# A change to a kernel

A Trainium2 kernel in raw Bass. Each change is traced through the code before it is run; then its result is given, and at the end why.

## The inputs

From the reference program:

~~~python
kernel_name = 'mk_decoder_postln_d1_seqx_r8_5c6ec9'
~~~

The reference program's inputs, by name, type and shape:

~~~text
x: float32 [16, 64, 256]
ctx_1024: float32 [16, 64, 128]
L0_attn_Wq: float32 [256, 256]
L0_attn_Wk: float32 [256, 256]
L0_attn_Wv: float32 [256, 256]
L0_attn_Wo: float32 [256, 256]
L0_attn_Wbeta: float32 [256, 16]
L0_attn_ln_w: float32 [16, 16]
L0_attn_ln_b: float32 [16, 16]
L0_attn_Wg1: float32 [256, 16]
L0_attn_Wg2: float32 [16, 256]
L0_attn_norm_w: float32 [256]
L0_xattn_Wq: float32 [256, 2048]
L0_xattn_Wk: float32 [128, 2048]
L0_xattn_Wv: float32 [128, 2048]
L0_xattn_Wo: float32 [2048, 256]
L0_xattn_gq: float32 [128]
L0_xattn_gk: float32 [128]
L0_ffn_w_gate_up: float32 [1408, 256]
L0_ffn_w_down: float32 [256, 704]
~~~

## The kernel

This version passes the check below. Parts that the changes do not touch are left out, as marked.

~~~python
from contextlib import ExitStack
import concourse.bass as bass
from concourse import mybir
F32 = mybir.dt.float32
BF16 = mybir.dt.bfloat16
ALU = mybir.AluOpType
ACT = mybir.ActivationFunctionType
AX = mybir.AxisListType
P = 128
B, T, D = 16, 64, 256
H, DH, C = 16, 16, 16
NCH = T // C
KT = D // P
XH, XD, CD = 16, 128, 128
FF = 704
NT = B * T // P
CW = KT * B * C
G = KT * B
NW1 = 2 * FF // P
NK2 = (FF + P - 1) // P
FFL = FF - (NK2 - 1) * P
FP = FF // 2
# ... lines 23 to 28 stand in the diff
    with stack:
        slab_words = 53200
        stack.enter_context(nc.sbuf_tensor("slab", [P, slab_words], F32))
        base = nc.sbuf_base - slab_words * 4
        cursor = [0]
        at_of = {}
        def place(name, words, dtype=F32, parts=P, over=None):
            n = words if dtype == F32 else words * 2
            if over:
                at_of[name] = at_of[over]
                return nc.alloc_sbuf_tensor_at(name, [parts, n], dtype, offset=base + at_of[over] * 4)
            at_of[name] = cursor[0]
            t = nc.alloc_sbuf_tensor_at(name, [parts, n], dtype, offset=base + cursor[0] * 4)
            cursor[0] += (words + 7) // 8 * 8
            assert cursor[0] <= slab_words, (name, cursor[0])
            return t
        ident = place("ident", P)
        ident_b = place("ident_b", P // 2, BF16)
        ones = place("ones", P)
        mask_h = place("mask_h", 32)
        tri = place("tri", C)
        eps_t = place("eps_t", 8)
        mhalf = place("mhalf", 16)
        gqs = place("gqs", 8)
        gks = place("gks", 8)
        ctx2 = place("ctx2", B * CD)
        mvo = place("mvo", XH * D)
# ... lines 56 to 60 left out
        ogt = place("ogt", KT * B * T)
        kt_at = cursor[0]
        kt = place("kt", XH * B * T)
        after_kt = cursor[0]
        cursor[0] = kt_at
        w1n = place("w1n", NW1 * D)
        w1q = place("w1q", NW1 * D // 2, BF16)
        w2n = place("w2n", KT * FF)
        xwv = place("xwv", XH * XD)
        xwo = place("xwo", XH * D)
# ... lines 71 to 79 stand in the diff
        kq = place("kq", NCH * G * 2 * C)
        xn = place("xn", NT * D, over="kq")
        xwk = place("xwk", XH * XD)
        ctxt = place("ctxt", B * T)
        kraw = place("kraw", XH * XD)
        kss = place("kss", XH)
        krs = place("krs", XH)
        junk = place("junk", 2 * P, BF16)
        qbR = place("qbR", NCH * CW)
        sgR = place("sgR", NCH * CW)
        negeta = place("negeta", NCH * G)
        wR, bR, w2R, nwR = (place(n, KT * 32) for n in ("wR", "bR", "w2R", "nwR"))
        chain_at = cursor[0]
        kR = place("kR", NCH * CW)
        xt = place("xt", KT * B * T, over="kraw")
        tmp1 = place("tmp1", NCH * CW, over="ogt")
# ... lines 96 to 98 left out
        wg1 = place("wg1", KT * DH)
        wg2 = place("wg2", D, parts=DH)
        g1t = place("g1t", B * T, parts=DH)
        ss = place("ss", NCH * G)
        sd = place("sd", NCH * G)
        xwvt = place("xwvt", XH * CD, over="kraw")
        diag = place("diag", NW1 * P)
        w2q = place("w2q", KT * FF // 2, BF16)
        prelim_end = cursor[0]
        cursor[0] = chain_at
        khR, xc, sq, xh, gw = (place(n, CW) for n in ("khR", "xc", "sq", "xh", "gw"))
        gx = place("gx", CW, over="sq")
        dd = place("dd", CW, over="khR")
        uR = place("uR", CW, over="sq")
# ... lines 113 to 127 stand in the diff
        qtok = place("qtok", 2 * BANK)
        qt = place("qt", XH * P)
        rq = place("rq", XH)
        mx = place("mx", XH)
        sm = place("sm", XH)
        rsm = place("rsm", XH)
        pr = place("pr", 2 * XH * T)
        pt = place("pt", XH * T)
        cxp = place("cxp", XH * P)
# ... lines 137 to 156 left out
        ps = stack.enter_context(nc.psum_tensor("ps", [P, 8 * BANK], F32))
        def bank(n, w=BANK, at=0):
            return ps[:, n * BANK + at:n * BANK + at + w]
        sems = {}
        def sem(name):
            if name not in sems:
                sems[name] = stack.enter_context(nc.semaphore(name))
            return sems[name]
        def groups(ap, w):
            return ap.rearrange("p (g w) -> p g w", w=w)
        def spread(ap, n, w):
            return ap.rearrange("p (g o) -> p g o", o=1).broadcast_to([P, n, w])
        def per_feature(ap):
            return ap.rearrange("p (a o w) -> p a o w", o=1, w=32).broadcast_to([P, KT, B // 2, 32])
        def chunk4(ap):
            return ap.rearrange("p (a b w) -> p a b w", a=KT, w=32)
        def block_of(ap):
# ... lines 174 to 179 stand in the diff
            jobs.append((kind, key, by))
        for n in range(4):
            job("xt", n, by="act" if n < 2 else "dve")
        for kind, by in (("k", "dve"), ("q", "act"), ("v", "dve"), ("beta", "act")):
            for hh in range(KT):
                for half in range(2):
                    job(kind, hh, half, by=by)
# ... lines 187 to 191 left out
        for n in range(2):
            job("ctxt", n, by="act")
# ... lines 194 to 204 left out
        index_of = {(k, key): n for n, (k, key, _) in enumerate(jobs)}
# ... lines 206 to 209 left out
        for i in range(-1, NT + 2):
            if 0 <= i - 1 < NT:
                turns += [("cp", i - 1, n, "act") for n in range(4)]
            if 0 <= i - 2 < NT:
                turns += [("xqt", i - 2, 0, "act")] + [("gu", i - 2, n, "dve") for n in range(4)]
            if 0 <= i + 1 < NT:
                turns += [("wo", i + 1, 0, "dve")]
            if 0 <= i - 1 < NT:
                turns += [("y", i - 1, 0, "dve")]
            if 0 <= i - 2 < NT:
                turns += [("hqt", i - 2, 0, "act"), ("down", i - 2, 0, "dve")]
            if 0 <= i + 1 < NT:
                turns += [("x1t", i + 1, 0, "act")]
        turn_of = {t[:3]: n for n, t in enumerate(turns)}
        def turn_emptied(kind, i, n=0):
            at = turn_of[(kind, i, n)]
            by = turns[at][3]
            return sem("turn_" + by), sum(1 for t in turns[:at + 1] if t[3] == by)
        tps = []
        for i in range(NT + 1):
            if i >= 1:
                tps += [("pt", i - 1, 0), ("pt", i - 1, 1)]
# ... lines 232 to 237 stand in the diff
            def load(dst, src, name):
                sp.dma_start(dst, src).then_inc(sem("ld_" + name), 16)
            def load_x():
# ... lines 241 to 246 left out
                load(t[:, :].rearrange("p (k n) -> p k n", k=KT), w.rearrange("(k p) n -> p k n", p=P), name)
            load(wg2[:, :], Wg2, "wg")
            load(w1n[:, :].rearrange("p (k n) -> p k n", n=D), w1_in.rearrange("(k p) n -> p k n", p=P), "w1")
# ... lines 250 to 259 stand in the diff
                sp.wait_ge(sem("x3_ready"), i + 1)
                sp.dma_start(o[i * P:(i + 1) * P, :], x3[:, (i % 2) * D:(i % 2 + 1) * D]).then_inc(sem("stored%d" % (i % 2)), 16)
            sp.wait_ge(sem("stored0"), 16 * (NT // 2))
            sp.wait_ge(sem("stored1"), 16 * (NT // 2))
        @block.tensor
        def _(pe):
            mm = nc.tensor.matmul
            def wait(pair):
                pe.wait_ge(*pair)
            def open_job(kind, *key):
                n = index_of[(kind, key)]
# ... lines 271 to 273 left out
            def done(ins):
                ins.then_inc(sem("job_done"), 1)
            pe.wait_ge(sem("consts"), 3)
            for n in range(4):
# ... lines 278 to 281 left out
                for t in range(4):
                    i = half * 4 + t
                    last = nc.tensor.transpose(bank(bk, P, t * P), xn[:, i * D + kt_ * P:i * D + (kt_ + 1) * P], ident[:, :])
                done(last)
# ... lines 286 to 334 left out
            for n in range(3):
                bk = open_job("s1", n)
                w = min(BANK, NW1 * P - n * BANK)
                last = mm(bank(bk, w), ones[:, :], diag[:, n * BANK:n * BANK + w], start=True, stop=True)
                done(last)
# ... lines 340 to 342 left out
            done(mm(bank(bk, D), ones[:, :], diag[:, 0:D], start=True, stop=True))
            pe.wait_ge(sem("w1q_ready"), 1)
            for n in range(4):
                k, part = n // 2, n % 2
                bk = open_job("w1t", n)
                o = bank(bk).bitcast(BF16)
                lo, hi = (0, 6) if part == 0 else (6, NW1)
                for t in range(lo, hi):
                    last = nc.tensor.transpose(o[:, (t - lo) * P:(t - lo + 1) * P], w1q[:, t * D + k * P:t * D + (k + 1) * P], ident_b[:, :])
                done(last)
            pe.wait_ge(sem("w2q_ready"), 1)
            for n in range(2):
                bk = open_job("w2t", n)
                o = bank(bk).bitcast(BF16)
                for t in range(3):
                    k = n * 3 + t
                    w = P if k < NK2 - 1 else FFL
                    for r in range(KT):
# ... lines 361 to 436 stand in the diff
                    wait(turn_emptied(*turns[at - 2][:3]))
                return 6 + at % 2
            def turn_done(ins):
                ins.then_inc(sem("turn_done"), 1)
            def q_quarter(i, qn):
                n = 4 * i + qn
                if qn == 0:
# ... lines 444 to 448 left out
                for k in range(KT):
                    last = mm(bank(n % 2), x1t[:, (i % 2) * D + k * P:(i % 2) * D + (k + 1) * P],
                              xwq[:, k * XH * XD + qn * BANK:k * XH * XD + (qn + 1) * BANK], start=k == 0, stop=k == KT - 1)
# ... lines 452 to 457 left out
            def q_transpose(i, n):
                pe.wait_ge(sem("q_evac"), 4 * i + n + 1)
                bk = open_tp("qt", i, n)
                for t in range(4):
                    last = nc.tensor.transpose(bank(bk, P, t * P), qtok[:, (n % 2) * BANK + t * P:(n % 2) * BANK + (t + 1) * P], ident[:, :])
                last.then_inc(sem("tp_done"), 1)
            def p_transpose(i):
                pe.wait_ge(sem("p_ready"), i + 1)
                for n in range(2):
                    bk = open_tp("pt", i, n)
                    for t in range(4):
                        col = (i % 2) * XH * T + (n * 4 + t) * P
# ... lines 470 to 503 left out
            def gate_up(i):
                wait(turn_emptied("xqt", i))
                for n in range(4):
                    bk = open_turn("gu", i, n)
                    col = (n % 2) * FF + (n // 2) * FP
# ... lines 509 to 512 left out
            def ffn_down(i):
# ... lines 514 to 522 left out
                for k in range(NK2):
                    w = P if k < NK2 - 1 else FFL
                    last = mm(bank(bk, D), hqt[0:w, k * P:(k + 1) * P], w2t[0:w, k * D:(k + 1) * D], start=k == 0, stop=k == NK2 - 1)
                turn_done(last)
            def ttt_out(i):
                bk = open_turn("wo", i)
                for k in range(KT):
                    last = mm(bank(bk, D), ogt[:, k * B * T + i * P:k * B * T + (i + 1) * P], wo[:, k * D:(k + 1) * D],
                              start=k == 0, stop=k == KT - 1)
                turn_done(last)
            def x1_transpose(i):
                pe.wait_ge(sem("x1_ready"), i + 1)
                bk = open_turn("x1t", i)
                for k in range(KT):
                    last = nc.tensor.transpose(bank(bk, P, k * P), xn[:, i * D + k * P:i * D + (k + 1) * P], ident[:, :])
# ... lines 538 to 544 stand in the diff
                    q_quarter(i, 0)
                    q_quarter(i, 1)
                if prev:
# ... lines 548 to 578 left out
        def _(act):
            A = nc.scalar.activation
# ... lines 581 to 613 left out
            A(sd[:, :], ss[:, :], ACT.Sqrt, bias=eps_t[:, 0:1], scale=1.0).then_inc(sem("k_root"), 1)
# ... lines 615 to 625 left out
            for hh in range(KT):
                for half in range(2):
                    bk = job_at("gate", hh, half)
                    emptied(A(chunk_halves(tmp1, hh, half), bank(bk).rearrange("p (c w) -> p c w", c=2), ACT.Sigmoid))
            for n in range(2):
                bk = job_at("ctxt", n)
                emptied(A(ctxt[:, n * BANK:(n + 1) * BANK], bank(bk), ACT.Copy))
            for n in range(4):
                bk = job_at("xwvt", n)
                emptied(A(xwvt[:, n * BANK:(n + 1) * BANK], bank(bk), ACT.Copy))
            for n in range(8):
                bk = job_at("mvo", n)
                emptied(A(mvo[:, n * BANK:(n + 1) * BANK], bank(bk), ACT.Copy))
            for n in range(3):
                bk = job_at("s1", n)
                w = min(BANK, NW1 * P - n * BANK)
                emptied(A(s1[:, n * BANK:n * BANK + w], bank(bk, w), ACT.Copy))
            bk = job_at("s2", 0)
            emptied(A(s2[:, :], bank(bk, D), ACT.Copy))
            for n in range(4):
                bk = job_at("w1t", n)
                k, part = n // 2, n % 2
                lo, hi = (0, 6) if part == 0 else (6, NW1)
                emptied(A(w1t[:, (k * NW1 + lo) * P:(k * NW1 + hi) * P], bank(bk).bitcast(BF16)[:, 0:(hi - lo) * P], ACT.Copy))
            bk = job_at("w2t", 0)
            emptied(A(w2t[:, 0:3 * D], bank(bk).bitcast(BF16)[:, 0:3 * D], ACT.Copy))
            bk = job_at("w2t", 1)
# ... lines 653 to 703 stand in the diff
                return 6 + at % 2
            def freed(ins):
                ins.then_inc(sem("turn_act"), 1)
            def q_quarter(i, qn):
                n = 4 * i + qn
# ... lines 709 to 711 left out
                if n >= 2:
                    j, m = (i, qn - 2) if qn >= 2 else (i - 1, qn + 2)
                    act.wait_ge(sem("tp_done"), tp_of[("qt", j, m)] + 1)
                if qn == 0 and i >= 1:
                    act.wait_ge(sem("rq_ready"), i)
                for t in range(4):
                    h = qn * 4 + t
                    A(qjunk[:, t * P:(t + 1) * P], bank(n % 2, P, t * P), ACT.Square, accum_out=qraw_ss[:, h:h + 1])
                A(qtok[:, (n % 2) * BANK:(n % 2 + 1) * BANK], bank(n % 2), ACT.Copy).then_inc(sem("q_evac"), 1)
            def tp_out(kind, i, n):
                at = tp_of[(kind, i, n)]
                act.wait_ge(sem("tp_done"), at + 1)
                if kind == "qt":
                    if n == 0 and i >= 1:
                        act.wait_ge(sem("sc_done"), i)
                    ins = A(qt[:, n * BANK:(n + 1) * BANK], bank(2 + at % 2), ACT.Copy, scale=gqs[:, 0:1])
                else:
                    ins = A(pt[:, n * BANK:(n + 1) * BANK], bank(2 + at % 2), ACT.Copy)
# ... lines 730 to 737 left out
            def exp_p(i):
                act.wait_ge(sem("z_ready"), i + 1)
                z = pr[:, (i % 2) * XH * T:(i % 2 + 1) * XH * T]
                A(z, z, ACT.Exp, scale=XD ** -0.5).then_inc(sem("e_ready"), 1)
# ... lines 742 to 788 left out
        def _(dve):
            V = nc.vector
            steps = [0]
            def step(ins):
                steps[0] += 1
                ins.then_inc(sem("dve_step"), 1)
                dve.wait_ge(sem("dve_step"), steps[0])
# ... lines 796 to 802 left out
            V.tensor_copy(wbrep[:, :].rearrange("p (g e) -> p g e", e=DH), spread(wbeta[:, :], KT * H, DH)).then_inc(sem("wbrep_ready"), 1)
# ... lines 804 to 811 left out
            V.tensor_reduce(mask_h[:, :], kb[:, 0:P].rearrange("p (j w) -> p w j", w=32), AX.X, ALU.add).then_inc(sem("masks"), 1)
            V.tensor_reduce(tri[:, :], kb[:, P:2 * P].rearrange("p (j w) -> p w j", w=C), AX.X, ALU.add).then_inc(sem("masks"), 1)
# ... lines 814 to 820 left out
            V.tensor_reduce(ss[:, :], groups(tmp1[:, :], DH), AX.X, ALU.add).then_inc(sem("k_sumsq"), 1)
# ... lines 822 to 828 left out
            V.tensor_tensor(groups(kR[:, :], DH), groups(kR[:, :], DH), spread(ss[:, :], NCH * G, DH), ALU.mult)\
# ... lines 830 to 837 left out
            step(V.tensor_scalar(negeta[:, :].rearrange("p (g o) -> p g o", o=1), groups(sgR[:, :], DH)[:, :, 0:1], -2.0, None, ALU.mult))
            dve.wait_ge(sem("prep_act"), emptied_by(index_of[("gate", (1, 1))])[1])
            V.transpose(sgR[:, :], tmp1[:, :]).then_inc(sem("g_rows"), 1)
            for name, src, n, w, q in (("w1", w1n, NW1, D, w1q), ("w2", w2n, KT, FF, w2q)):
                dve.wait_ge(sem("ld_" + name), 16)
                step(V.tensor_reduce(ss[:, 0:n], groups(src[:, 0:n * w], w), AX.X, ALU.max, apply_absolute_value=True))
                if name == "w2":
                    dve.wait_ge(sem("diag_ready"), 1)
                step(V.tensor_scalar(sd[:, 0:n], ss[:, 0:n], 1.0 / 127.0, Q_EPS, ALU.mult, ALU.max))
# ... lines 847 to 864 stand in the diff
                if c == 0:
                    dve.wait_ge(sem("p_rows"), 1)
                    step(V.tensor_reduce(m1[:, :], groups(pR[:, own], DH), AX.X, ALU.add))
                    step(V.tensor_scalar(rn[:, :], ne, TTT_EPS ** -0.5, None, ALU.mult))
                    step(V.scalar_tensor_tensor(out=groups(dd[:, :], DH), in0=spread(m1[:, :], G, DH), scalar=-1.0 / DH,
# ... lines 870 to 882 stand in the diff
                    step(V.tensor_tensor(groups(xh[:, :], DH), groups(xc[:, :], DH), spread(rs[:, :], G, DH), ALU.mult))
                    step(V.tensor_tensor(chunk4(gw[:, :]), chunk4(xh[:, :]), per_feature(w2R[:, :]), ALU.mult))
                    step(V.tensor_tensor(gw[:, :], gw[:, :], pR[:, own], ALU.add))
                    step(V.tensor_tensor(gx[:, :], gw[:, :], xh[:, :], ALU.mult))
                    V.tensor_reduce(m1[:, :], groups(gw[:, :], DH), AX.X, ALU.add)
                    step(V.tensor_reduce(m2[:, :], groups(gx[:, :], DH), AX.X, ALU.add))
                    V.tensor_tensor(rn[:, :], rs[:, :], ne, ALU.mult)
                    step(V.scalar_tensor_tensor(out=groups(dd[:, :], DH), in0=spread(m1[:, :], G, DH), scalar=-1.0 / DH,
                                                in1=groups(gw[:, :], DH), op0=ALU.mult, op1=ALU.add))
                    step(V.tensor_tensor(groups(gx[:, :], DH), groups(xh[:, :], DH), spread(m2[:, :], G, DH), ALU.mult))
# ... lines 893 to 927 stand in the diff
                dve.wait_ge(sem("og_final"), c + 1)
                o = ogt[:, :].rearrange("p (a b c s) -> p c a b s", a=KT, b=B, c=NCH)[:, c]
                ins = V.transpose(o, oR[:, :])
                ins.then_inc(sem("o_feat"), 1)
            kb_rows(0)
            a_masked(0)
            for c in range(NCH):
# ... lines 935 to 948 stand in the diff
            V.tensor_copy(junk[:, 0:1], ors[:, 0:1]).then_inc(sem("ttt_done"), 1)
            def turn(kind, i, n=0):
                at = turn_of[(kind, i, n)]
                dve.wait_ge(sem("turn_done"), at + 1)
                return 6 + at % 2
            def freed(ins, kind, i, n=0):
                ins.then_inc(sem("turn_dve"), 1)
                dve.wait_ge(*turn_emptied(kind, i, n))
# ... lines 957 to 963 left out
            def quantise(dst, src, scale_to):
                step(V.tensor_reduce(am[:, 0:1], src, AX.X, ALU.max, apply_absolute_value=True))
                step(V.tensor_scalar(scale_to, am[:, 0:1], 1.0 / 127.0, Q_EPS, ALU.mult, ALU.max))
                step(V.reciprocal(inv[:, 0:1], scale_to))
                step(V.tensor_scalar(dst[0], src, inv[:, 0:1], ROUND, ALU.mult, ALU.add))
                return V.tensor_scalar(dst[1], dst[0], ROUND, None, ALU.subtract)
            dve.wait_ge(sem("ld_x"), 64)
            for i in range(-1, NT + 2):
                cur, prev, last2, nxt = 0 <= i < NT, 0 <= i - 1 < NT, 0 <= i - 2 < NT, 0 <= i + 1 < NT
                if cur:
                    z = pr[:, (i % 2) * XH * T:(i % 2 + 1) * XH * T]
                    s = ps[:, 4 * BANK:6 * BANK]
# ... lines 976 to 979 left out
                    V.tensor_tensor(groups(z, T), groups(s, T), spread(mx[:, :], XH, T), ALU.subtract).then_inc(sem("s_read"), 1)
# ... lines 981 to 1024 left out
        def _(pool):
            GP = nc.gpsimd
            steps = [0]
            def step(ins):
                steps[0] += 1
                ins.then_inc(sem("pool_step"), 1)
                pool.wait_ge(sem("pool_step"), steps[0])
# ... lines 1032 to 1050 left out
            GP.memset(junk[:, 0:1], 0.0).then_inc(sem("mask_parts"), 1)
            pool.wait_ge(sem("ld_vec"), 16 * 12)
            GP.tensor_tensor(w2R[:, :], wR[:, :], wR[:, :], ALU.mult).then_inc(sem("consts"), 1)
            def k_blocks(c):
                if c >= 1:
                    pool.wait_ge(sem("a_done"), c)
                    pool.wait_ge(sem("kbr_ready"), c)
# ... lines 1058 to 1062 left out
            for c in range(NCH):
                own = slice(c * CW, (c + 1) * CW)
                if c == 0:
                    pool.wait_ge(sem("prep_dve"), sum(1 for j in jobs if j[2] == "dve"))
                step(GP.tensor_tensor(pR[:, own], kR[:, own], pR[:, own], ALU.subtract))
                step(GP.tensor_tensor(chunk4(pR[:, own]), chunk4(pR[:, own]), per_feature(bR[:, :]), ALU.add))
                ins = GP.tensor_tensor(chunk4(pR[:, own]), chunk4(pR[:, own]), per_feature(wR[:, :]), ALU.mult)
                if c == NCH - 1:
# ... lines 1071 to 1074 left out
            GP.tensor_tensor(groups(w1n[:, :], D), groups(w1n[:, :], D), spread(ss[:, 64:64 + NW1], NW1, D), ALU.mult)\
                .then_inc(sem("w1_scaled"), 1)
            idb = ident[:, :].rearrange("p (o w) -> p o w", o=1)
            GP.tensor_tensor(groups(diag[:, :], P), idb.broadcast_to([P, NW1, P]), spread(sd[:, 0:NW1], NW1, P), ALU.mult)\
                .then_inc(sem("diag_ready"), 1)
            pool.wait_ge(sem("w2_scale"), 1)
            GP.tensor_tensor(groups(w2n[:, :], FF), groups(w2n[:, :], FF), spread(ss[:, 64:64 + KT], KT, FF), ALU.mult)\
                .then_inc(sem("w2_scaled"), 1)
            pool.wait_ge(sem("job_done"), index_of[("s1", (2,))] + 1)
            GP.tensor_tensor(groups(diag[:, 0:D], P), idb.broadcast_to([P, KT, P]), spread(sd[:, 0:KT], KT, P), ALU.mult)\
                .then_inc(sem("diag_ready"), 1)
            pool.wait_ge(sem("q_rows"), 1)
# ... lines 1087 to 1097 stand in the diff
                pool.wait_ge(sem("ors_ready"), 2 * c + 1)
                if c == 0:
                    pool.wait_ge(sem("g_rows"), 1)
                step(GP.tensor_tensor(groups(oR[:, :], DH), groups(oxc[:, :], DH), spread(ors[:, :], G, DH), ALU.mult))
                step(GP.tensor_tensor(chunk4(oR[:, :]), chunk4(oR[:, :]), per_feature(wR[:, :]), ALU.mult))
                step(GP.tensor_tensor(oR[:, :], oR[:, :], qbR[:, own], ALU.add))
                GP.tensor_tensor(oR[:, :], oR[:, :], sgR[:, own], ALU.mult).then_inc(sem("og_ready"), 1)
            def out_scaled(c):
                pool.wait_ge(sem("ors_ready"), 2 * c + 2)
# ... lines 1107 to 1118 stand in the diff
            out_scaled(NCH - 1)
            norms = [0]
            def inverse_root():
                norms[0] += 1
                pool.wait_ge(sem("var_ready"), norms[0])
                step(GP.tensor_scalar(rstd[:, 1:2], mv[:, 1:2], LN_EPS, None, ALU.add))
                GP.tensor_tensor(rstd[:, 0:1], rstd[:, 1:2], mhalf[:, 0:1], ALU.pow).then_inc(sem("rstd_ready"), 1)
            pool.wait_ge(sem("ttt_done"), 1)
            for i in range(-1, NT + 2):
                cur, prev, last2, nxt = 0 <= i < NT, 0 <= i - 1 < NT, 0 <= i - 2 < NT, 0 <= i + 1 < NT
                if cur:
                    z = pr[:, (i % 2) * XH * T:(i % 2 + 1) * XH * T]
                    pool.wait_ge(sem("q_evac"), 4 * i + 4)
                    step(GP.tensor_scalar(rq[:, :], qraw_ss[:, :], 1.0 / XD, RMS_EPS, ALU.mult, ALU.add))
                    GP.tensor_tensor(rq[:, :], rq[:, :], mhalf[:, :], ALU.pow).then_inc(sem("rq_ready"), 1)
                    pool.wait_ge(sem("rq_ready"), i + 1)
                    pool.wait_ge(sem("s_read"), i + 1)
                    GP.tensor_tensor(groups(z, T), groups(z, T), spread(rq[:, :], XH, T), ALU.mult).then_inc(sem("z_ready"), 1)
                    pool.wait_ge(sem("rsm_ready"), i + 1)
                    GP.tensor_tensor(groups(z, T), groups(z, T), spread(rsm[:, :], XH, T), ALU.mult).then_inc(sem("p_ready"), 1)
# ... lines 1139 to 1145 left out
def kernel(**inputs):
# ... lines 1147 to 1152 left out
    for name in _INS:
        a = _np.ascontiguousarray(inputs[name])
        arrays[f"in_{name}_dram"] = a
        args.append(nc.dram_tensor(f"in_{name}_dram", a.shape, _mybir.dt.from_np(a.dtype), kind="ExternalInput").ap())
    for i, (shape, dtype) in enumerate(_OUTS):
        dt = _mybir.dt.from_np(_np.dtype(dtype))
        args.append(nc.dram_tensor(f"out_{i}_dram", shape, dt, kind="ExternalOutput").ap())
# ... lines 1160 to 1163 left out
~~~

## The check

Each version is built for the chip and then run in the instruction-level simulator with its race detector on. The run must end, and the outputs must be finite and agree with the reference within bounds. A version can fail by a data race, a semaphore race, a deadlock, NaN or inf, wrong values, a read of memory that it has not written, or a refusal by the build. The simulator fills memory that was never written with NaN and refuses most reads of bytes that still belong to an earlier tile.

## Change 1, to the kernel above

~~~diff
--- before.py
+++ after.py
@@ -23,6 +23,9 @@
 ROUND = 12582912.0
 TTT_EPS, RMS_EPS, LN_EPS, Q_EPS = 1e-6, 1e-5, 1e-5, 1e-8
 BANK = 512
+GW = 2 * C + 32
+KEY_BANKS, KEY_LAG = 3, 3
+NKU = 4 * NT
 def decoder_block(nc, x, ctx_in, Wq, Wk, Wv, Wo, Wbeta, ln_w, ln_b, Wg1, Wg2, norm_w,
                   XWq, XWk, XWv, XWo, gq, gk, w1_in, w2_in, out):
     stack = ExitStack()
@@ -71,9 +74,7 @@
         assert cursor[0] <= kt_at + 6 * XH * P
         cursor[0] = kt_at + 6 * XH * P
         pR = place("pR", NCH * CW)
-        at2 = place("at2", 2 * CW)
-        oxc = place("oxc", CW)
-        osq = place("osq", CW)
+        ak = place("ak", G * (C + 32))
         assert cursor[0] <= after_kt
         cursor[0] = after_kt
         ttt_at = cursor[0]
@@ -113,15 +114,16 @@
         uT = place("uT", CW, over="xc")
         ubt = place("ubt", 2 * CW, over="xh")
         ub = place("ub", 2 * CW)
-        st2 = place("st2", 2 * 2 * CW)
+        st = place("st", 2 * CW)
+        sup = place("sup", CW)
         m1, m2, vs, sdc, rs, rn = (place(n, G) for n in ("m1", "m2", "vs", "sdc", "rs", "rn"))
-        oR = place("oR", CW)
+        qhR, oxc, osq, oR = (place(n, CW) for n in ("qhR", "oxc", "osq", "oR"))
         om, ovs, osd, ors = (place(n, G) for n in ("om", "ovs", "osd", "ors"))
         cursor[0] = max(cursor[0], prelim_end)
         kb = place("kb", 2 * CW)
-        kbr = place("kbr", 2 * CW)
         cursor[0] = ttt_at + NT * D
         xwq = place("xwq", KT * XH * XD)
+        assert cursor[0] <= at_of["xwk"] + XH * XD
         x1t = place("x1t", 2 * KT * P)
         qraw_ss = place("qss", XH)
         qjunk = place("qjunk", BANK)
@@ -174,6 +176,7 @@
             n = ap.shape[1]
             return ap.rearrange("p g (o s) -> p g o s", o=1).broadcast_to([P, n, 2, C])
         mask4 = mask_h[:, :].rearrange("p (o h s) -> p o h s", o=1, h=2).broadcast_to([P, G, 2, C])
+        mask_half = mask_h[:, :].rearrange("p (o h s) -> p o h s", o=1, h=2).broadcast_to([P, B, 2, C])
         kq_g = kq[:, :].rearrange("p (g t s) -> p t g s", t=2, s=C)
         jobs = []
         def job(kind, *key, by):
@@ -232,6 +235,13 @@
             if i < NT:
                 tps += [("qt", i, n) for n in range(4)]
         tp_of = {t: n for n, t in enumerate(tps)}
+        key_turns = []
+        for n in range(NKU + KEY_LAG):
+            if n < NKU:
+                key_turns.append(("project", n))
+            if n >= KEY_LAG:
+                key_turns.append(("transpose", n - KEY_LAG))
+        key_of = {t: n for n, t in enumerate(key_turns)}
         block = stack.enter_context(nc.Block())
         @block.sync
         def _(sp):
@@ -250,10 +260,9 @@
             load(w2n[:, :].rearrange("p (k n) -> p k n", n=FF), w2_in.rearrange("(k p) n -> p k n", p=P), "w2")
             load(xwo[:, :].rearrange("p (h n) -> p h n", n=D), XWo.rearrange("(h p) n -> p h n", p=XD), "xwo")
             load(wo[:, :].rearrange("p (k n) -> p k n", k=KT), Wo.rearrange("(k p) n -> p k n", p=P), "wo")
-            sp.wait_ge(sem("qh_done"), NCH)
+            sp.wait_ge(sem("mg_done"), 2 * NCH)
             load_x()
-            sp.wait_ge(sem("ttt_done"), 1)
-            sp.wait_ge(sem("kt_ready"), NT * 4)
+            sp.wait_ge(sem("key_done"), key_of[("project", NKU - 1)] + 1)
             load(xwq[:, :].rearrange("p (k n) -> p k n", k=KT), XWq.rearrange("(k p) n -> p k n", p=P), "xwq")
             o = out.rearrange("b t d -> (b t) d")
             for i in range(NT):
@@ -361,76 +370,75 @@
                         last = nc.tensor.transpose(o[0:w, (t * KT + r) * P:(t * KT + r + 1) * P],
                                                    w2q[:, r * FF + k * P:r * FF + k * P + w], ident_b[:, :])
                 done(last)
-            def k_project(i):
-                for qn in range(4):
-                    n = 4 * i + qn
-                    if n >= 1:
-                        pe.wait_ge(sem("k_evac"), n)
-                    mm(bank(6), ctxt[:, i * P:(i + 1) * P], xwk[:, qn * BANK:(qn + 1) * BANK], start=True, stop=True)\
-                        .then_inc(sem("k_done"), 1)
-            def k_transpose(i):
-                pe.wait_ge(sem("k_scaled"), i + 1)
-                for n in range(4):
-                    m = 4 * i + n
-                    if m >= 1:
-                        pe.wait_ge(sem("kt_ready"), m)
+            def key_bank(kind, n):
+                at = key_of[(kind, n)]
+                if at >= KEY_BANKS:
+                    pe.wait_ge(sem("key_emptied"), at - KEY_BANKS + 1)
+                return 5 + at % KEY_BANKS
+            def key_unit(n):
+                if n < NKU:
+                    i, qn = n // 4, n % 4
+                    bk = key_bank("project", n)
+                    mm(bank(bk), ctxt[:, i * P:(i + 1) * P], xwk[:, qn * BANK:(qn + 1) * BANK], start=True, stop=True)\
+                        .then_inc(sem("key_done"), 1)
+                m = n - KEY_LAG
+                if m >= 0:
+                    bk = key_bank("transpose", m)
+                    pe.wait_ge(sem("k_scaled"), m + 1)
                     for t in range(4):
-                        h = n * 4 + t
-                        last = nc.tensor.transpose(bank(7, P, t * P), kraw[:, h * XD:(h + 1) * XD], ident[:, :])
-                    last.then_inc(sem("kt_done"), 1)
-            def tiles():
-                for g in range(G):
+                        h = m % 4 * 4 + t
+                        last = nc.tensor.transpose(bank(bk, P, t * P), kraw[:, h * XD:(h + 1) * XD], ident[:, :])
+                    last.then_inc(sem("key_done"), 1)
+            def tiles(h):
+                for g in range(h * B, (h + 1) * B):
                     for j in range(4):
                         yield g, j, slice(32 * j, 32 * j + 32)
             def scores_ttt(c):
                 pe.wait_ge(sem("kb_ready"), c + 1)
-                for g, j, part in tiles():
-                    col = ((c * G + g) * 2 + 1) * C
-                    last = mm(ps[part, 4 * BANK + g * C:4 * BANK + (g + 1) * C], kb[part, g * 32:(g + 1) * 32],
-                              kq[part, col:col + C], start=True, stop=True)
+                if c >= 1:
+                    pe.wait_ge(sem("at_ready"), c)
+                for h in range(KT):
+                    for g, j, part in tiles(h):
+                        col = ((c * G + g) * 2 + 1) * C
+                        last = mm(ps[part, 4 * BANK + g * C:4 * BANK + (g + 1) * C], kb[part, g * 32:(g + 1) * 32],
+                                  kq[part, col:col + C], start=True, stop=True)
                 last.then_inc(sem("a_done"), 1)
-            def state_products(c):
-                pe.wait_ge(sem("s_ready"), c)
-                if c >= 2:
-                    pe.wait_ge(sem("qh_read"), c - 1)
-                for g, j, part in tiles():
-                    at = (c % 2) * 2 * BANK + g * 32
+            def state_products(c, h):
+                pe.wait_ge(sem("s_ready"), 2 * (c - 1) + h + 1)
+                for g, j, part in tiles(h):
                     col = (c * G + g) * 2 * C
-                    last = mm(ps[part, at:at + 32], st2[part, (c % 2) * 2 * CW + g * 32:(c % 2) * 2 * CW + (g + 1) * 32],
-                              kq[part, col:col + 32], start=g % B == 0, stop=False, skip_group_check=True)
+                    last = mm(ps[part, g * GW:g * GW + 2 * C], st[part, g * 32:(g + 1) * 32],
+                              kq[part, col:col + 2 * C], start=g % (BANK // GW) == 0, stop=False, skip_group_check=True)
                 last.then_inc(sem("kh_done"), 1)
-            def own_terms(c):
+            def own_terms(c, h):
                 pe.wait_ge(sem("at_ready"), c + 1)
-                for g, j, part in tiles():
-                    at = (c % 2) * 2 * BANK + g * 32 + C
-                    last = mm(ps[part, at:at + C], ub[part, g * 32:(g + 1) * 32],
-                              at2[part, (c % 2) * CW + g * C:(c % 2) * CW + (g + 1) * C],
-                              start=c == 0 and g % B == 0, stop=True, skip_group_check=True)
-                last.then_inc(sem("qh_done"), 1)
-            def state_update(c):
                 pe.wait_ge(sem("kbr_ready"), c + 1)
-                pe.wait_ge(sem("at_ready"), c + 1)
-                for g, j, part in tiles():
-                    at = 4 * BANK + g * 32
-                    last = mm(ps[part, at:at + 32], kbr[part, g * 32:(g + 1) * 32], ub[part, g * 32:(g + 1) * 32],
-                              start=True, stop=True)
-                last.then_inc(sem("st_done"), 1)
+                pe.wait_ge(sem("ub_ready"), 2 * c + h + 1)
+                w = C + 32 if c < NCH - 1 else C
+                for g, j, part in tiles(h):
+                    last = mm(ps[part, g * GW + C:g * GW + C + w], ub[part, g * 32:(g + 1) * 32],
+                              ak[part, g * (C + 32):g * (C + 32) + w],
+                              start=c == 0 and g % (BANK // GW) == 0, stop=True, skip_group_check=True)
+                last.then_inc(sem("mg_done"), 1)
             for by in ("act", "dve"):
                 pe.wait_ge(sem("prep_" + by), sum(1 for j in jobs if j[2] == by))
             scores_ttt(0)
             for c in range(NCH):
-                if c > 0:
-                    k_transpose(2 * c - 1)
-                k_project(2 * c)
-                pe.wait_ge(sem("ub_ready"), c + 1)
+                for k in range(2):
+                    key_unit(8 * c + k)
                 if c < NCH - 1:
-                    state_update(c)
-                    state_products(c + 1)
                     scores_ttt(c + 1)
-                own_terms(c)
-                k_transpose(2 * c)
-                k_project(2 * c + 1)
-            k_transpose(NT - 1)
+                for k in range(2, 5):
+                    key_unit(8 * c + k)
+                own_terms(c, 0)
+                own_terms(c, 1)
+                for k in range(5, 8):
+                    key_unit(8 * c + k)
+                if c < NCH - 1:
+                    state_products(c + 1, 0)
+                    state_products(c + 1, 1)
+            for k in range(KEY_LAG):
+                key_unit(NKU + k)
             def open_turn(kind, i, n=0):
                 at = turn_of[(kind, i, n)]
                 if at >= 2:
@@ -538,7 +546,7 @@
                 turn_done(last)
             pe.wait_ge(sem("ttt_done"), 1)
             pe.wait_ge(sem("ld_wo"), 16)
-            pe.wait_ge(sem("kt_ready"), 4 * NT)
+            pe.wait_ge(sem("key_emptied"), len(key_turns))
             for i in range(-1, NT + 2):
                 cur, prev, last2, nxt = 0 <= i < NT, 0 <= i - 1 < NT, 0 <= i - 2 < NT, 0 <= i + 1 < NT
                 if cur:
@@ -653,51 +661,45 @@
             A(w2t[:, 3 * D:5 * D], bank(bk).bitcast(BF16)[:, 0:2 * D], ACT.Copy)
             emptied(A(w2t[0:FFL, 5 * D:6 * D], bank(bk)[0:FFL, :].bitcast(BF16)[:, 2 * D:3 * D], ACT.Copy))
             act.wait_ge(sem("ld_gain"), 32)
-            def k_quarter(i, qn):
-                act.wait_ge(sem("k_done"), 4 * i + qn + 1)
-                if 4 * i + qn >= 1:
-                    act.wait_ge(sem("k_evac"), 4 * i + qn)
-                if qn == 0 and i >= 1:
-                    act.wait_ge(sem("kt_done"), 4 * i)
-                for t in range(4):
-                    h = qn * 4 + t
-                    A(junk[:, t * P:(t + 1) * P], bank(6, P, t * P), ACT.Square, accum_out=kss[:, h:h + 1])
-                A(kraw[:, qn * BANK:(qn + 1) * BANK], bank(6), ACT.Copy).then_inc(sem("k_evac"), 1)
-            def k_out(i):
-                for n in range(4):
-                    act.wait_ge(sem("kt_done"), 4 * i + n + 1)
-                    A(kt[:, (4 * i + n) * BANK:(4 * i + n + 1) * BANK], bank(7), ACT.Copy, scale=gks[:, 0:1])\
-                        .then_inc(sem("kt_ready"), 1)
-            def o_square(c):
-                act.wait_ge(sem("oxc_ready"), c + 1)
-                A(osq[:, :], oxc[:, :], ACT.Square).then_inc(sem("osq_ready"), 1)
-                act.wait_ge(sem("ovs_ready"), 2 * c + 1)
-                A(osd[:, :], ovs[:, :], ACT.Sqrt, bias=eps_t[:, 0:1], scale=1.0 / DH).then_inc(sem("osd_ready"), 1)
-            def o_square2(c):
-                act.wait_ge(sem("og_ready"), c + 1)
-                A(osq[:, :], oR[:, :], ACT.Square).then_inc(sem("osq_ready"), 1)
-                act.wait_ge(sem("ovs_ready"), 2 * c + 2)
-                A(osd[:, :], ovs[:, :], ACT.Sqrt, bias=eps_t[:, 0:1], scale=1.0 / DH).then_inc(sem("osd_ready"), 1)
+            def key_wait(kind, n):
+                at = key_of[(kind, n)]
+                act.wait_ge(sem("key_done"), at + 1)
+                return 5 + at % KEY_BANKS
+            def key_unit(n):
+                if n < NKU:
+                    bk = key_wait("project", n)
+                    if n >= 1:
+                        act.wait_ge(sem("key_emptied"), key_of[("project", n - 1)] + 1)
+                    if n >= 4:
+                        act.wait_ge(sem("key_done"), key_of[("transpose", n - 4)] + 1)
+                    for t in range(4):
+                        h = n % 4 * 4 + t
+                        A(junk[:, t * P:(t + 1) * P], bank(bk, P, t * P), ACT.Square, accum_out=kss[:, h:h + 1])
+                    A(kraw[:, n % 4 * BANK:(n % 4 + 1) * BANK], bank(bk), ACT.Copy).then_inc(sem("key_emptied"), 1)
+                m = n - KEY_LAG
+                if m >= 0:
+                    bk = key_wait("transpose", m)
+                    A(kt[:, m * BANK:(m + 1) * BANK], bank(bk), ACT.Copy, scale=gks[:, 0:1]).then_inc(sem("key_emptied"), 1)
+            def root_of(vs, out, ready, n, done):
+                act.wait_ge(sem(ready), n)
+                A(out[:, :], vs[:, :], ACT.Sqrt, bias=eps_t[:, 0:1], scale=1.0 / DH).then_inc(sem(done), 1)
             for c in range(NCH):
+                key_unit(8 * c)
                 if c > 0:
-                    act.wait_ge(sem("xc_ready"), c)
-                    A(sq[:, :], xc[:, :], ACT.Square).then_inc(sem("sq_ready"), 1)
-                    act.wait_ge(sem("vs_ready"), c)
-                    A(sdc[:, :], vs[:, :], ACT.Sqrt, bias=eps_t[:, 0:1], scale=1.0 / DH).then_inc(sem("sd_ready"), 1)
+                    root_of(vs, sdc, "vs_ready", c, "sd_ready")
+                for k in range(1, 5):
+                    key_unit(8 * c + k)
                 if c > 0:
-                    k_out(2 * c - 1)
-                for qn in range(4):
-                    k_quarter(2 * c, qn)
+                    root_of(ovs, osd, "ovs_ready", 2 * c - 1, "osd_ready")
+                for k in range(5, 7):
+                    key_unit(8 * c + k)
                 if c > 0:
-                    o_square(c - 1)
-                k_out(2 * c)
-                for qn in range(4):
-                    k_quarter(2 * c + 1, qn)
-                if c > 0:
-                    o_square2(c - 1)
-            o_square(NCH - 1)
-            o_square2(NCH - 1)
-            k_out(NT - 1)
+                    root_of(ovs, osd, "ovs_ready", 2 * c, "osd_ready")
+                key_unit(8 * c + 7)
+            for k in range(KEY_LAG):
+                key_unit(NKU + k)
+            for n in (1, 2):
+                root_of(ovs, osd, "ovs_ready", 2 * (NCH - 1) + n, "osd_ready")
             def turn(kind, i, n=0):
                 at = turn_of[(kind, i, n)]
                 act.wait_ge(sem("turn_done"), at + 1)
@@ -847,18 +849,20 @@
                 V.reciprocal(ss[:, 64:64 + n], sd[:, 0:n]).then_inc(sem(name + "_scale"), 1)
                 dve.wait_ge(sem(name + "_scaled"), 1)
                 V.tensor_scalar(q[:, 0:n * w], src[:, 0:n * w], ROUND, ROUND, ALU.add, ALU.subtract).then_inc(sem(name + "q_ready"), 1)
+            ak_g = groups(ak[:, :], C + 32)
             def kb_rows(c):
                 dve.wait_ge(sem("kb_ready"), c + 1)
                 if c >= 1:
-                    dve.wait_ge(sem("st_done"), c)
-                V.transpose(kbr[:, :], kb[:, :]).then_inc(sem("kbr_ready"), 1)
+                    dve.wait_ge(sem("mg_done"), 2 * c)
+                V.transpose(ak_g[:, :, C:C + 32], groups(kb[:, :], 32)).then_inc(sem("kbr_ready"), 1)
             def a_masked(c):
                 dve.wait_ge(sem("a_done"), c + 1)
-                if c >= 2:
-                    dve.wait_ge(sem("qh_done"), c - 1)
                 m = tri[:, :].rearrange("p (o s) -> p o s", o=1).broadcast_to([P, G, C])
-                V.tensor_tensor(groups(at2[:, (c % 2) * CW:(c % 2 + 1) * CW], C), groups(bank(4), C), m, ALU.mult)\
-                    .then_inc(sem("at_ready"), 1)
+                V.tensor_tensor(ak_g[:, :, 0:C], groups(bank(4), C), m, ALU.mult).then_inc(sem("at_ready"), 1)
+            def half_bank(h, lo, hi):
+                return ps[:, h * B * GW:(h + 1) * B * GW].rearrange("p (g w) -> p g w", w=GW)[:, :, lo:hi]
+            def half_of(t, h, w):
+                return groups(t[:, h * B * w:(h + 1) * B * w], w)
             def chain(c):
                 own = slice(c * CW, (c + 1) * CW)
                 ne = negeta[:, c * G:(c + 1) * G]
@@ -870,13 +874,13 @@
                                                 in1=groups(pR[:, own], DH), op0=ALU.mult, op1=ALU.add))
                     step(V.tensor_tensor(groups(uR[:, :], DH), groups(dd[:, :], DH), spread(rn[:, :], G, DH), ALU.mult))
                 else:
-                    kh = ps[:, (c % 2) * 2 * BANK:(c % 2 + 1) * 2 * BANK].rearrange("p (g t s) -> p t g s", t=2, s=C)[:, 0]
-                    dve.wait_ge(sem("kh_done"), c)
-                    step(V.transpose(khR[:, :], kh))
+                    for h in range(KT):
+                        dve.wait_ge(sem("kh_done"), 2 * (c - 1) + h + 1)
+                        step(V.transpose(half_of(khR, h, C), half_bank(h, 0, C)))
                     step(V.tensor_reduce(m1[:, :], groups(khR[:, :], DH), AX.X, ALU.add))
-                    V.scalar_tensor_tensor(out=groups(xc[:, :], DH), in0=spread(m1[:, :], G, DH), scalar=-1.0 / DH,
-                                           in1=groups(khR[:, :], DH), op0=ALU.mult, op1=ALU.add).then_inc(sem("xc_ready"), 1)
-                    dve.wait_ge(sem("sq_ready"), c)
+                    step(V.scalar_tensor_tensor(out=groups(xc[:, :], DH), in0=spread(m1[:, :], G, DH), scalar=-1.0 / DH,
+                                                in1=groups(khR[:, :], DH), op0=ALU.mult, op1=ALU.add))
+                    step(V.tensor_tensor(sq[:, :], xc[:, :], xc[:, :], ALU.mult))
                     V.tensor_reduce(vs[:, :], groups(sq[:, :], DH), AX.X, ALU.add).then_inc(sem("vs_ready"), 1)
                     dve.wait_ge(sem("sd_ready"), c)
                     step(V.reciprocal(rs[:, :], sdc[:, :]))
@@ -893,35 +897,39 @@
                     step(V.scalar_tensor_tensor(out=dd[:, :], in0=gx[:, :], scalar=-1.0 / DH, in1=dd[:, :], op0=ALU.mult, op1=ALU.add))
                     step(V.tensor_tensor(groups(uR[:, :], DH), groups(dd[:, :], DH), spread(rn[:, :], G, DH), ALU.mult))
                 step(V.transpose(uT[:, :], uR[:, :]))
-                step(V.tensor_tensor(ubt[:, :].rearrange("p (g h s) -> p g h s", h=2, s=C), block_of(groups(uT[:, :], C)), mask4, ALU.mult))
-                if c >= 1:
-                    dve.wait_ge(sem("qh_done"), c)
-                V.transpose(ub[:, :], ubt[:, :]).then_inc(sem("ub_ready"), 1)
-            def state(c):
-                dve.wait_ge(sem("st_done"), c + 1)
-                new = st2[:, ((c + 1) % 2) * 2 * CW:((c + 1) % 2 + 1) * 2 * CW]
-                upd = ps[:, 4 * BANK:6 * BANK]
-                if c == 0:
-                    V.tensor_copy(new, upd).then_inc(sem("s_ready"), 1)
-                else:
-                    V.tensor_tensor(new, st2[:, (c % 2) * 2 * CW:(c % 2 + 1) * 2 * CW], upd, ALU.add).then_inc(sem("s_ready"), 1)
+                for h in range(KT):
+                    step(V.tensor_tensor(ubt[:, h * CW:(h + 1) * CW].rearrange("p (g h s) -> p g h s", h=2, s=C),
+                                         block_of(half_of(uT, h, C)), mask_half, ALU.mult))
+                    if c >= 1:
+                        dve.wait_ge(sem("mg_done"), 2 * c)
+                    V.transpose(ub[:, h * CW:(h + 1) * CW], ubt[:, h * CW:(h + 1) * CW]).then_inc(sem("ub_ready"), 1)
+            def after_own_terms(c, h):
+                dve.wait_ge(sem("mg_done"), 2 * c + h + 1)
+                V.transpose(half_of(qhR, h, C), half_bank(h, C, 2 * C)).then_inc(sem("qh_read"), 1)
+                if c < NCH - 1:
+                    own = slice(h * CW, (h + 1) * CW)
+                    dve.wait_ge(sem("qh_read"), 2 * c + h + 1)
+                    if c == 0:
+                        V.transpose(groups(st[:, own], 32), half_bank(h, 2 * C, GW)).then_inc(sem("s_ready"), 1)
+                    else:
+                        step(V.transpose(groups(sup[:, :], 32), half_bank(h, 2 * C, GW)))
+                        V.tensor_tensor(st[:, own], st[:, own], sup[:, :], ALU.add).then_inc(sem("s_ready"), 1)
+                        dve.wait_ge(sem("s_ready"), 2 * c + h + 1)
+            def mean_square(x):
+                step(V.tensor_tensor(osq[:, :], x, x, ALU.mult))
+                V.tensor_reduce(ovs[:, :], groups(osq[:, :], DH), AX.X, ALU.add).then_inc(sem("ovs_ready"), 1)
             def out_a(c):
-                qh = ps[:, (c % 2) * 2 * BANK:(c % 2 + 1) * 2 * BANK].rearrange("p (g t s) -> p t g s", t=2, s=C)[:, 1]
-                dve.wait_ge(sem("qh_done"), c + 1)
-                if c >= 1:
-                    dve.wait_ge(sem("o_feat"), c)
-                V.transpose(oR[:, :], qh).then_inc(sem("qh_read"), 1)
-                dve.wait_ge(sem("qh_read"), c + 1)
-                step(V.tensor_reduce(om[:, :], groups(oR[:, :], DH), AX.X, ALU.add))
-                V.scalar_tensor_tensor(out=groups(oxc[:, :], DH), in0=spread(om[:, :], G, DH), scalar=-1.0 / DH,
-                                       in1=groups(oR[:, :], DH), op0=ALU.mult, op1=ALU.add).then_inc(sem("oxc_ready"), 1)
-                dve.wait_ge(sem("osq_ready"), 2 * c + 1)
-                V.tensor_reduce(ovs[:, :], groups(osq[:, :], DH), AX.X, ALU.add).then_inc(sem("ovs_ready"), 1)
+                dve.wait_ge(sem("qh_read"), 2 * c + 2)
+                step(V.tensor_reduce(om[:, :], groups(qhR[:, :], DH), AX.X, ALU.add))
+                step(V.scalar_tensor_tensor(out=groups(oxc[:, :], DH), in0=spread(om[:, :], G, DH), scalar=-1.0 / DH,
+                                            in1=groups(qhR[:, :], DH), op0=ALU.mult, op1=ALU.add))
+                mean_square(oxc[:, :])
+            def out_a2(c):
                 dve.wait_ge(sem("osd_ready"), 2 * c + 1)
                 V.reciprocal(ors[:, :], osd[:, :]).then_inc(sem("ors_ready"), 1)
             def out_b(c):
-                dve.wait_ge(sem("osq_ready"), 2 * c + 2)
-                V.tensor_reduce(ovs[:, :], groups(osq[:, :], DH), AX.X, ALU.add).then_inc(sem("ovs_ready"), 1)
+                dve.wait_ge(sem("og_ready"), c + 1)
+                mean_square(oR[:, :])
                 dve.wait_ge(sem("osd_ready"), 2 * c + 2)
                 V.reciprocal(ors[:, :], osd[:, :]).then_inc(sem("ors_ready"), 1)
             def out_c(c):
@@ -935,14 +943,18 @@
                 chain(c)
                 if c >= 1:
                     out_a(c - 1)
+                after_own_terms(c, 0)
+                if c >= 1:
+                    out_a2(c - 1)
+                after_own_terms(c, 1)
                 if c < NCH - 1:
-                    state(c)
                     kb_rows(c + 1)
                     a_masked(c + 1)
                 if c >= 1:
                     out_b(c - 1)
                     out_c(c - 1)
             out_a(NCH - 1)
+            out_a2(NCH - 1)
             out_b(NCH - 1)
             out_c(NCH - 1)
             dve.wait_ge(sem("o_feat"), NCH)
@@ -1087,11 +1099,13 @@
             for c in range(NCH):
                 own = slice(c * CW, (c + 1) * CW)
                 step(GP.tensor_tensor(chunk4(qbR[:, own]), chunk4(qbR[:, own]), per_feature(bR[:, :]), ALU.add))
-            def k_scale(i):
-                pool.wait_ge(sem("k_evac"), 4 * i + 4)
-                step(GP.tensor_scalar(krs[:, :], kss[:, :], 1.0 / XD, RMS_EPS, ALU.mult, ALU.add))
-                step(GP.tensor_tensor(krs[:, :], krs[:, :], mhalf[:, :], ALU.pow))
-                GP.tensor_tensor(groups(kraw[:, :], XD), groups(kraw[:, :], XD), spread(krs[:, :], XH, XD), ALU.mult)\
+            def k_scale(n):
+                own = slice(n % 4 * BANK, (n % 4 + 1) * BANK)
+                head = slice(n % 4 * 4, (n % 4 + 1) * 4)
+                pool.wait_ge(sem("key_emptied"), key_of[("project", n)] + 1)
+                step(GP.tensor_scalar(krs[:, head], kss[:, head], 1.0 / XD, RMS_EPS, ALU.mult, ALU.add))
+                step(GP.tensor_tensor(krs[:, head], krs[:, head], mhalf[:, 0:4], ALU.pow))
+                GP.tensor_tensor(groups(kraw[:, own], XD), groups(kraw[:, own], XD), spread(krs[:, head], 4, XD), ALU.mult)\
                     .then_inc(sem("k_scaled"), 1)
             def out_gated(c):
                 own = slice(c * CW, (c + 1) * CW)
@@ -1107,12 +1121,14 @@
                 step(GP.tensor_tensor(groups(oR[:, :], DH), groups(oR[:, :], DH), spread(ors[:, :], G, DH), ALU.mult))
                 GP.tensor_tensor(chunk4(oR[:, :]), chunk4(oR[:, :]), per_feature(nwR[:, :]), ALU.mult).then_inc(sem("og_final"), 1)
             for c in range(NCH):
-                k_scale(2 * c)
                 if c < NCH - 1:
                     k_blocks(c + 1)
+                for k in range(5):
+                    k_scale(8 * c + k)
                 if c >= 1:
                     out_gated(c - 1)
-                k_scale(2 * c + 1)
+                for k in range(5, 8):
+                    k_scale(8 * c + k)
                 if c >= 1:
                     out_scaled(c - 1)
             out_gated(NCH - 1)
~~~

### Trace

1. Hunks in order.
 - Constants: `GW` = 2·16+32 = 64, `KEY_BANKS` = `KEY_LAG` = 3, `NKU` = 4·8 = 32.
 - The tail of `kt`: `at2`, `oxc` and `osq` leave, `ak` (32·48 = 1536 words) enters.
 - The chain region: `st`, `sup`, `qhR`, `oxc`, `osq`, `oR`; `kbr` is removed; an assert on `xwq` is added.
 - `mask_half`, and the `key_turns` table.
 - SP waits on `mg_done` and `key_done`.
 - PE: key units on banks 5–7, state and output merged in banks 0–3, scores in bank 4; then the entry wait of the tail.
 - ACT: `key_unit` and `root_of`.
 - DVE: `kb_rows`, `a_masked`, `chain`, `after_own_terms`, `out_a`, `out_a2`, `out_b`, main order.
 - Pool: `k_scale` per quarter, loop order.

2. Space. G = 32, CW = 512. Up to `xwo` the `kt` overlay holds 2816+1408+1408+2048+4096 = 11776 ≤ 12288. Then `pR` 2048 and `ak` 1536 end at 15872 ≤ 16384. The chain region is 2560+1024+1024+512+192+2048+128 = 7488 words against 6464 before, but `kbr` gives back 1024, so the extent does not grow. `xwq` runs from `ttt_at`+2048 to +6144. With `kq` (4096) first, `xwk` ends at +6144, so the assert holds with equality.

3. Does a chain buffer cover live preparation data? `m1` moves from offset 5632 to 5120 of the region. Before `chain(0)`, DVE runs `a_masked(0)`, which waits `a_done` 1. PE gives that only after waiting every `prep_act` and `prep_dve`. `chain(0)` also waits `p_rows` before writing over `kR`. Closed. `ak` is written earlier, in `kb_rows(0)`, but it lies past offset 12288, where no preparation buffer sits.

4. PSUM map. 32 groups × 64 = 2048 words are banks 0–3, 8 groups a bank; half h owns banks 2h and 2h+1. A group's columns are kh 0–15, qh 16–31, update 32–63. Bank 4 holds 32·16 = 512 scores. No matmul output crosses a bank: g·64+16+48 = (g+1)·64.

5. Written bits. At c = 0, `start=c == 0 and g % (BANK // GW) == 0` is true at g = 0, 8, 16, 24 for each j, so each bank × quadrant is cleared once and the other groups overwrite. At c = 1, `state_products` starts at the same g, clearing the whole bank, and writes columns 0–31. `own_terms(1)` has start false: qh has set bits and adds, columns 32–63 have clear bits and overwrite. The Trainium skill's PSUM page says a matmul without `first_mm` decides this element by element and that clearing covers bank × quadrant, so the mixed instruction is sound. At c = 3, w = 16 and no update is written or read.

6. Does the clear come before DVE has read the bank? `state_products(c, h)` waits `s_ready` 2(c−1)+h+1. That increment follows the update's transpose (stepped for c ≥ 1, its own increment at c = 0) and a wait on `qh_read` 2c+h+1. All reads of half h precede it. The kh reads are stepped in `chain`, before `ub_ready` lets `own_terms` write. While PE writes half 1, DVE reads half 0 in other banks. Closed.

7. Mathematics. The old update was `kbr`ᵀ·`ub`; the new one is `ub`ᵀ·`kbr`, its transpose. DVE transposes 32×32 blocks into `st`/`sup`, restoring it. `half_bank` and `groups(st[:, own], 32)` are both [128, 16, 32]. For kh and qh, [128, 16, 16] streams pair two groups per block, as the earlier strided transpose did with the whole range. Half h of `uT` is 256 words and fills 512 words of `ubt` through `mask_half` [128, 16, 2, 16]. Shapes agree.

8. `ak` reuse. `kb_rows(c+1)` waits `mg_done` 2(c+1), all own terms of c. `a_masked(c+1)` follows it on the queue, so the lost `qh_done` wait is covered. `scores_ttt(c+1)` waits `at_ready` c+1 before rewriting bank 4. `ub` waits `mg_done` 2c. `st` is rewritten only after `mg_done` 2c+h+1, later on PE than its readers. `sup` is reused by h = 1 only after the `s_ready` wait. Closed.

9. Key turns. The order is P0 P1 P2 P3 T0 P4 T1 … P31 T28 T29 T30 T31, 64 entries; for n ≥ 3, P(n) is index 2n−3 and T(m) is 2m+4. PE, ACT and the table walk it alike, so counts and indices match, and `key_emptied` reaches 64 at the tail's wait. P4 (index 5, bank 7) needs three emptied, that is P2 out of bank 7. `kraw` slot n%4 is rewritten after `key_done` of T(n−4), which needed `k_scaled` n−3; `kss` and `krs` slots are protected through the same chain. T31 waits `k_scaled` 32.

10. Does `kt` overwrite live data? T24–T27 land on `pR` slices 0–3, T28–T30 on `ak`. T24 is in ACT's unit 27, T25 in 28: slices 0 and 1, long read. T26 and T27 follow `root_of(ovs, ..., 5)`, which comes from `out_a(2)`, after `chain(3)` has read its slice. T28 is in unit 31 and waits a PE transpose issued after both `own_terms(3, h)`; the TensorE page states that matmuls complete in program order. Closed.

11. Deadlock, middle trip c = 2. PE: units 16, 17, scores(3), 18–20, own terms, 21–23, products. Scores(3) needs Pool's `k_blocks(3)`, first in Pool's trip and needing `a_done` 3 and `kbr_ready` 3, both from trip 1. ACT passes unit 16, then the root for `chain(2)`; T13 there needs `k_scale(13)`, of Pool's trip 1, after `out_gated(0)`, which needs `out_a2(0)` on DVE in trip 1. ACT's ovs root 3 comes after unit 20, needing T17 and so `k_scale(17)`, within Pool's first five. PE's units 21–23 need at most `k_scale(20)`, also before `out_gated(1)`. ACT's root 4 needs `out_b(1)`, which needs `og_ready` 2 and a_masked(3), neither dependent on unit 23. Pool's `k_scale(23)` then `out_scaled(1)` release `out_c(1)`. No cycle. First trip: no roots, PE needs only `kb_ready` and `at_ready`. Last: the three drain units precede the final two roots, ovs 7 and 8, matching `out_a(3)` and `out_b(3)`.

12. `oR` lost the `o_feat` wait. Now Pool writes it in `out_gated(c)` after `ors_ready` 2c+1, from a reciprocal later on the DVE queue than the `out_c(c-1)` transpose. Does that imply the transpose has finished reading? The PSUM page calls VectorE's queue strict FIFO, though FIFO issue alone is not completion. Between them stand stepped DVE instructions (`out_a`'s reduce and centring), and the DRAIN rule has the next op start only after the pipe empties. Low risk. `oxc` is rewritten after `og_ready`, `ors` after `og_ready` and `og_final`, `osd` after a later `ovs_ready`, `qhR` after stepped reads in `out_a`.

13. SP. `load_x` overwrites `kq` after `mg_done` 8, later on PE than the last products and scores. `xwq` overwrites `xwk` and the rest of `kq` after `key_done` 60, index 59 = P31. The removed `ttt_done` wait guarded nothing else in those bytes under the placement of step 2. Banks 0–3 pass to the tail after `ttt_done`, 5–7 after `key_emptied` 64.

14. New operands: Pool touches only SBUF; `mhalf[:, 0:4]` matches a four-head slice; fp32 PSUM reads by DVE have one PSUM input each. Lines left out could use a removed semaphore, but no printed line does.

15. Weighing: no fault remains. The riskiest access is `own_terms` accumulating qh and overwriting the update in one instruction, closed by the `start=g % (BANK // GW) == 0` clear in `state_products` behind `s_ready`. Second is the `oR` hand-over in step 12. The forecast is that the version passes.

Verdict before the run: it passes the check (chance of passing: 83 in 100).

### Result

The version passed the check.

## Why change 1 passed

A near version deadlocked:

~~~text
DeadlockException: Deadlock detected!
simulate(): machine quiescent with 35 timeline(s) still parked — deadlock:
  core 0 I-186: parked on SemWait { wait: SyncWait { sync_type: semaphore, id: 112, ant_name: Some("kt_ready"), wait_mode: sem_ge_imm, wait_value: Some(32), wait_reg: None }, receive_overhead_ns: 0 }
  core 0 I-2116: parked on SemWait { wait: SyncWait { sync_type: semaphore, id: 112, ant_name: Some("kt_ready"), wait_mode: sem_ge_imm, wait_value: Some(32), wait_reg: None }, receive_overhead_ns: 29 }
[cut]
~~~

From that version to this one:

~~~diff
--- before.py
+++ after.py
@@ -124,4 +124,5 @@
         cursor[0] = ttt_at + NT * D
         xwq = place("xwq", KT * XH * XD)
+        assert cursor[0] <= at_of["xwk"] + XH * XD
         x1t = place("x1t", 2 * KT * P)
         qraw_ss = place("qss", XH)
@@ -262,6 +263,5 @@
             sp.wait_ge(sem("mg_done"), 2 * NCH)
             load_x()
-            sp.wait_ge(sem("ttt_done"), 1)
-            sp.wait_ge(sem("kt_ready"), NT * 4)
+            sp.wait_ge(sem("key_done"), key_of[("project", NKU - 1)] + 1)
             load(xwq[:, :].rearrange("p (k n) -> p k n", k=KT), XWq.rearrange("(k p) n -> p k n", p=P), "xwq")
             o = out.rearrange("b t d -> (b t) d")
@@ -547,5 +547,5 @@
             pe.wait_ge(sem("ttt_done"), 1)
             pe.wait_ge(sem("ld_wo"), 16)
-            pe.wait_ge(sem("kt_ready"), 4 * NT)
+            pe.wait_ge(sem("key_emptied"), len(key_turns))
             for i in range(-1, NT + 2):
                 cur, prev, last2, nxt = 0 <= i < NT, 0 <= i - 1 < NT, 0 <= i - 2 < NT, 0 <= i + 1 < NT
~~~

The easiest break was a wait whose increments the change deletes. The change removes `k_out`, the only printed code that incremented `kt_ready`, and counts key transposes in `key_emptied` instead.

The near version still had `sp.wait_ge(sem("kt_ready"), NT * 4)` and `pe.wait_ge(sem("kt_ready"), 4 * NT)`. Both ask for 32 (NT = 8). The message shows two instructions, I-186 and I-2116, parked on `kt_ready` at 32; likely they are these two. The message does not give their engines.

The passing version waits on counts that are produced. PE's `key_emptied` wait uses `len(key_turns)`: 32 projections plus 32 transposes, and ACT increments once for each, giving 64. SP waits for `key_done` at index 59 plus 1, so 60, reached when P31 finishes and no later key unit reads `xwk`. By then `mg_done` has reached 8, so the scores and products that read `kq` are done. The assert confirms that `xwq` ends no later than `xwk`: both at `ttt_at` + 6144.

The rule comes from the code and message: every remaining wait needs enough increments.

On a chip. No chip run of this version is shown, and a pass in the simulator leaves that open.

The trace in hindsight. Step 9 decided it, with step 13: 64 entries, and P31 at index 59.

- Step 9 is false in "T(m) is 2m+4" for the last three: T29, T30 and T31 have indices 61, 62 and 63. The total and its conclusion stand.
- Step 3 is false in "past offset 12288, where no preparation buffer sits": `pR`, filled before the chain, sits at 12288–14335. `ak` starts at 14336, so they are disjoint.
- Step 11 is false in "PE needs only kb_ready and at_ready": in the first trip `own_terms(0, h)` also waits `kbr_ready` and `ub_ready`, `state_products(1, h)` waits `s_ready`, and the key units wait `key_emptied` and `k_scaled`. The conclusion of no cycle stands.
- Step 12 is false in "the next op start only after the pipe empties": the vector page says an op that is not held starts earlier. The stepped waits in `chain` and `out_a` carry the argument.

Step 14 left unseen uses of removed semaphores open; the pass settles that in the simulator.

To carry over. When a change replaces a producer loop and its semaphore, search every engine's later waits for the old name, and recount each replacement threshold from the new turn table.
